# Cross-attention, windowed self-attention with feed-forward layers, and a mixture of experts

A Trainium2 kernel in raw Bass, and a series of changes to it. Each change is traced through the code, then its result is given.

Each pass handles two sequences, one per slot, in four tiles of 128 rows. Every compute engine's work for a slot is a generator of steps, and `in_turn` interleaves the two slots by `TURNS`. PE fills three `act_psum` and four `dve_psum` banks in a counted order; the Scalar and Vector engines empty them in that order under `act_filled`, `act_emptied`, `dve_filled` and `dve_emptied`. Each softmax of `local_attention_steps` and `cross_attention_steps` runs in two halves of four heads, counted by `peak_ready`, `exp_done` and `rinv_ready`, with the Pool engine scaling the low half of `prob` and the Vector engine the high half. The experts accumulate in the single bank `moe_psum`, which the slots use one after the other, and SP makes the shifted copies and stores the result.

## The inputs

The reference program's inputs, by name, type and shape:

~~~text
x: float32 [4, 512, 128]
ctx_1024: float32 [4, 154, 128]
g_xattn: float32 [2]
g_ffn: float32 [2]
L0_xattn_Wq: float32 [128, 128]
L0_xattn_bq: float32 [128]
L0_xattn_Wk: float32 [128, 128]
L0_xattn_bk: float32 [128]
L0_xattn_Wv: float32 [128, 128]
L0_xattn_bv: float32 [128]
L0_ffn_wqkv: float32 [2, 128, 1536]
L0_ffn_q_scale: float32 [2, 64]
L0_ffn_k_scale: float32 [2, 64]
L0_ffn_wo: float32 [2, 512, 128]
L0_ffn_ln_g: float32 [2, 128]
L0_ffn_ln_b: float32 [2, 128]
L0_ffn_w1: float32 [2, 128, 682]
L0_ffn_b1: float32 [2, 682]
L0_ffn_w2: float32 [2, 341, 128]
L0_ffn_b2: float32 [2, 128]
L1_xattn_qkv_w: float32 [384, 128]
L1_xattn_qkv_b: float32 [384]
L1_xattn_sa_out_w: float32 [128, 128]
L1_xattn_sa_out_b: float32 [128]
L1_xattn_in_proj_w: float32 [384, 128]
L1_xattn_in_proj_b: float32 [384]
L1_xattn_mha_out_w: float32 [128, 128]
L1_xattn_mha_out_b: float32 [128]
L1_xattn_lin1_w: float32 [512, 128]
L1_xattn_lin1_b: float32 [512]
L1_xattn_lin2_w: float32 [128, 512]
L1_xattn_lin2_b: float32 [128]
L1_xattn_ln1_g: float32 [128]
L1_xattn_ln1_b: float32 [128]
L1_xattn_ln2_g: float32 [128]
L1_xattn_ln2_b: float32 [128]
L1_xattn_ln3_g: float32 [128]
L1_xattn_ln3_b: float32 [128]
L1_ffn_router_w: float32 [128, 64]
L1_ffn_router_b: float32 [64]
L1_ffn_w1: float32 [64, 128, 32]
L1_ffn_b1: float32 [64, 32]
L1_ffn_w2: float32 [64, 32, 128]
L1_ffn_b2: float32 [64, 128]
L1_ffn_sw1: float32 [2, 128, 256]
L1_ffn_sb1: float32 [2, 256]
L1_ffn_sw2: float32 [2, 256, 128]
L1_ffn_sb2: float32 [2, 128]
~~~

## The kernel

This version passes the check below. Parts that the changes do not touch are left out, as marked.

~~~python
from contextlib import ExitStack
import numpy as np
import concourse.bass as bass
from concourse import mybir
ALU = mybir.AluOpType
ACT = mybir.ActivationFunctionType
AX = mybir.AxisListType
F32 = mybir.dt.float32
BF16 = mybir.dt.bfloat16
BATCH, SEQ, D = 4, 512, 128
P = 128
TILES = SEQ // P
SLOTS = (0, 1)
CTX = 154
CH = CTX // 2
LAYERS, HEADS, DH, WINDOW = 2, 8, 64, 64
INNER = HEADS * DH
KEYS = P + WINDOW
HID = int(D * 4 * 2 / 3)
HID_W = [min(P, HID - m * P) for m in range(-(-HID // P))]
CA_HEADS, CA_DH = 8, 16
FF = 512
EXPERTS, TOPK, EXP_H = 64, 8, 32
ROUTED = EXPERTS * EXP_H // P
SHARED = 4
EPS = 1e-5
MASKED = -1.0e30
LOWEST = -3.0e38
ACT_BANKS, DVE_BANKS = 3, 4
HALF = HEADS // 2
LN_XATTN, LN_OUTER, LN_FF, LN_TGT, LN_1, LN_2, LN_3, LN_MOE = 0, 1, (2, 3), 4, 5, 6, 7, 8
CHUNKS = ROUTED + SHARED
PER_STEP = 2
STEPS = 8 + LAYERS * (1 + 2 * TILES + 1 + 2 * TILES + 2 + 5) + 7 + 2 * TILES + 2 + 7 + 4 + (CHUNKS + 2) // PER_STEP + 1
LEAD = 14
TOGETHER = 8
TURNS = [0, 1] * TOGETHER + [0, 0, 1] * LEAD + [0, 1] * (STEPS - TOGETHER - 2 * LEAD) + [1] * LEAD
SM_FIRST = 0
def sm_local(l, t):
    return 1 + TILES * l + t
def sm_cross(t):
    return 1 + TILES * LAYERS + t
def half_done(number, g):
    return 2 * number + g
def layout(names):
    at, out = 0, {}
    for name, w in names:
        out[name] = (at, w)
        at += w
    return out, at
COLS, N_COLS = layout([
# ... lines 52 to 54 left out
ROWS, N_ROWS = layout([
# ... lines 56 to 75 left out
def band_masks():
    i = np.arange(P)[:, None]
    j = np.arange(KEYS)[None, :] - WINDOW
    band = np.where((j <= i) & (j >= i - WINDOW), 0.0, MASKED)
    first = np.where(j < 0, MASKED, band)
    return np.stack([first, band], 1).reshape(P, 2 * KEYS).astype(np.float32)
def expert_selector():
    sel = np.zeros((EXPERTS, ROUTED, P), np.float32)
    for c in range(ROUTED):
        for j in range(P):
            sel[c * (P // EXP_H) + j // EXP_H, c, j] = 1.0
    return np.concatenate([sel, sel], 0).reshape(2 * EXPERTS, ROUTED * P)
def build(nc, a, out):
    ctx = ExitStack()
    with ctx:
        def sb(name, shape, dt=F32):
            return ctx.enter_context(nc.sbuf_tensor(name, shape, dt))
        def per_slot(name, shape, dt=F32):
            return [sb(f"{name}{u}", shape, dt) for u in SLOTS]
        def sem(name):
            return ctx.enter_context(nc.semaphore(name))
# ... lines 97 to 169 left out
        def route_view(u, k, n):
            return v_loc[u][:, k, 0:n]
# ... lines 172 to 182 left out
        def flat(t):
            return t[:].rearrange("p t d -> p (t d)")
        def col(name, k=0, n=P):
            at, _ = COLS[name]
            return cols[0:n, at + k:at + k + 1]
        def row(name, k=0, w=D, n=P):
            at, _ = ROWS[name]
            return rows[0:n, at + k * w:at + k * w + w]
        act_psum = [ctx.enter_context(nc.psum_tensor(f"act_psum{i}", [P, 512], F32)) for i in range(ACT_BANKS)]
        dve_psum = [ctx.enter_context(nc.psum_tensor(f"dve_psum{i}", [P, 512], F32)) for i in range(DVE_BANKS)]
        moe_psum = ctx.enter_context(nc.psum_tensor("moe_psum", [P, 512], F32))
# ... lines 194 to 199 left out
        def loop_sem(name):
            s = sem(name)
            loop_sem_numbers.append(s.num)
            return s
        def slot_sems(name):
            return [loop_sem(f"{name}{u}") for u in SLOTS]
        act_filled, act_emptied = loop_sem("act_filled"), loop_sem("act_emptied")
        dve_filled, dve_emptied = loop_sem("dve_filled"), loop_sem("dve_emptied")
        act_chain, dve_chain, pool_chain = loop_sem("act_chain"), loop_sem("dve_chain"), loop_sem("pool_chain")
        x_loaded, ctx_loaded = slot_sems("x_loaded"), slot_sems("ctx_loaded")
        ln_stats, ln_rstd, ln_done = slot_sems("ln_stats"), slot_sems("ln_rstd"), slot_sems("ln_done")
        peak_ready, exp_done = slot_sems("peak_ready"), slot_sems("exp_done")
        probs_lo_ready, probs_hi_ready = slot_sems("probs_lo_ready"), slot_sems("probs_hi_ready")
        sq_ready, sumsq_ready, rnorm_ready = slot_sems("sq_ready"), slot_sems("sumsq_ready"), slot_sems("rnorm_ready")
        partner_ready, turned_ready, k_ready = slot_sems("partner_ready"), slot_sems("turned_ready"), slot_sems("k_ready")
        own_ready, rinv_ready = slot_sems("own_ready"), slot_sems("rinv_ready")
        res_ready, shift_done = slot_sems("res_ready"), slot_sems("shift_done")
        diag_ready, diag_exp = slot_sems("diag_ready"), slot_sems("diag_exp")
        logit_ready, expw_ready, cw_ready = slot_sems("logit_ready"), slot_sems("expw_ready"), slot_sems("cw_ready")
        moe_filled, moe_emptied = loop_sem("moe_filled"), loop_sem("moe_emptied")
        x_stored = slot_sems("x_stored")
        with nc.Block() as block:
# ... lines 222 to 249 left out
            def _(act):
                act.wait_ge(small_loaded, 8 * 16)
                at, _ = ROWS["gates"]
                nc.scalar.activation(gate[:], rows[:, at:at + 4], ACT.Tanh).then_inc(gate_made, 1)
# ... lines 254 to 284 left out
        def one_pass(i_pass, block):
            act_item, dve_item = {}, {}
            def in_turn(slot_steps):
                steps = [slot_steps(u) for u in SLOTS]
                for u in TURNS:
                    next(steps[u])
                assert all(next(step, "done") == "done" for step in steps)
            @block.tensor
            def _(pe):
                def act_bank(name):
                    n = len(act_item)
                    act_item[name] = n
                    if n >= ACT_BANKS:
                        pe.wait_ge(act_emptied, n - ACT_BANKS + 1)
                    return act_psum[n % ACT_BANKS]
                def dve_bank(name):
                    n = len(dve_item)
                    dve_item[name] = n
                    if n >= DVE_BANKS:
                        pe.wait_ge(dve_emptied, n - DVE_BANKS + 1)
                    return dve_psum[n % DVE_BANKS]
                def transpose_tiles(name, src, u):
                    bank = act_bank(name)
                    for t in range(TILES):
                        last = nc.tensor.transpose(bank[:, t * P:(t + 1) * P], src[u][:, t, :], ident[:])
                    last.then_inc(act_filled, 1)
                def transpose_norm(name, ln, u):
                    pe.wait_ge(ln_done[u], ln + 1)
                    transpose_tiles(name, nrm, u)
                def local_attention_steps(l, u):
                    attn_w = wqkv[:, l, :]
                    def project_qk(t):
                        h = hTs[u][:, WINDOW + t * P:WINDOW + (t + 1) * P]
                        for k in range(2):
                            bank = act_bank(("qk", l, t, u, k))
                            nc.tensor.matmul(bank[:], h, attn_w[:, k * INNER:(k + 1) * INNER], start=True, stop=True)\
                              .then_inc(act_filled, 1)
                    def project_v(j):
                        n = P if j < TILES else WINDOW
                        bank = act_bank(("v_loc", l, j, u))
                        nc.tensor.matmul(bank[0:n, :], hTs[u][:, j * P:j * P + n], attn_w[:, 2 * INNER:3 * INNER],
                                         start=True, stop=True).then_inc(act_filled, 1)
                    def turn(t, u):
                        pe.wait_ge(turned_ready[u], TILES * l + t + 1)
# ... lines 329 to 334 left out
                        for c in range(INNER // P):
                            last = nc.tensor.transpose(bank[:, c * P:(c + 1) * P], turned[u][:, 1, c * P:(c + 1) * P], ident[:])
                        last.then_inc(dve_filled, 1)
                    def scores(t, u):
                        if t == 0:
                            pe.wait_ge(act_emptied, act_item["qT", l, TILES - 1, u] + 1)
                            pe.wait_ge(dve_emptied, dve_item["kT", l, TILES - 1, u] + 1)
                        for g in range(2):
                            for odd in range(2):
                                bank = dve_bank(("s_local", l, t, u, g, odd))
                                for i in range(2):
                                    c = 2 * g + i
                                    half = slice(DH * odd, DH * odd + DH)
                                    last = nc.tensor.matmul(bank[:, i * KEYS:(i + 1) * KEYS], qT[u][half, c, t * P:(t + 1) * P],
                                                            kT[u][half, c, t * P:t * P + KEYS], start=True, stop=True)
                                last.then_inc(dve_filled, 1)
                    def turn_probs(t, u):
                        for g in range(2):
                            pe.wait_ge((probs_lo_ready, probs_hi_ready)[g][u], sm_local(l, t))
                            bank = dve_bank(("pta", l, t, u, g))
                            for i in range(4):
                                last = nc.tensor.transpose(bank[:, i * P:(i + 1) * P], prob[u][:, 4 * g + i, 0:P], ident[:])
                            last.then_inc(dve_filled, 1)
                            bank = act_bank(("ptb", l, t, u, g))
                            for i in range(4):
                                last = nc.tensor.transpose(bank[0:WINDOW, i * P:(i + 1) * P], prob[u][:, 4 * g + i, P:KEYS], ident[:])
                            last.then_inc(act_filled, 1)
                    def mix_values(t, u):
                        pe.wait_ge(dve_emptied, dve_item["pta", l, t, u, 1] + 1)
                        pe.wait_ge(act_emptied, act_item["ptb", l, t, u, 1] + 1)
                        bank = act_bank(("oT", l, t, u))
# ... lines 366 to 371 left out
                    def project_out(t, u):
                        pe.wait_ge(act_emptied, act_item["oT", l, t, u] + 1)
                        bank = dve_bank(("attn_out", l, t, u))
                        for c in range(INNER // P):
                            last = nc.tensor.matmul(bank[:, 0:D], oT[u][:, c, :], wo[:, l, c, :],
                                                    start=(c == 0), stop=(c == INNER // P - 1))
                        last.then_inc(dve_filled, 1)
                    pe.wait_ge(act_emptied, act_item["hTs", l, u] + 1)
                    for t in range(TILES):
# ... lines 381 to 396 left out
                        if n >= 1:
                            project_out(n - 1, u)
                        if n < TILES:
                            turn_probs(n, u)
                        yield
                def cross_attention_steps(u):
                    def ca_scores(t, u):
                        if t == 0:
                            pe.wait_ge(act_emptied, act_item["q_ca", u, 1] + 1)
                        for j in range(4):
                            bank = dve_bank(("s_ca", t, u, j))
                            for c in range(2):
                                part = slice(32 * j, 32 * j + 32)
                                last = nc.tensor.matmul(bank[:, c * CTX:(c + 1) * CTX], qT[u][part, c, t * P:(t + 1) * P],
                                                        kcT[u][part, c, :], start=True, stop=True)
                            last.then_inc(dve_filled, 1)
                    def ca_turn_probs(t, u):
                        for g in range(2):
                            pe.wait_ge((probs_lo_ready, probs_hi_ready)[g][u], sm_cross(t))
                            for j, bank, filled in ((0, dve_bank(("pta_ca", t, u, g)), dve_filled),
                                                    (1, act_bank(("ptb_ca", t, u, g)), act_filled)):
                                for i in range(4):
                                    last = nc.tensor.transpose(bank[0:CH, i * P:(i + 1) * P],
                                                               prob[u][:, 4 * g + i, j * CH:(j + 1) * CH], ident[:])
                                last.then_inc(filled, 1)
                    def ca_mix(t, u):
                        pe.wait_ge(dve_emptied, dve_item["pta_ca", t, u, 1] + 1)
                        pe.wait_ge(act_emptied, act_item["ptb_ca", t, u, 1] + 1)
                        bank = act_bank(("oT_ca", t, u))
                        for h in range(CA_HEADS):
                            j, c = divmod(h, 2)
                            part = slice(32 * j, 32 * j + 32)
                            v = slice(c * P + 32 * j, c * P + 32 * j + 32)
                            for k, pt in enumerate((pta, ptb)):
                                last = nc.tensor.matmul(bank[part, c * P:(c + 1) * P], v_ctx[u][:, k, v], pt[u][0:CH, h, :],
                                                        start=(k == 0), stop=(k == 1))
                        last.then_inc(act_filled, 1)
                    def ca_project_out(t, u):
                        pe.wait_ge(act_emptied, act_item["oT_ca", t, u] + 1)
                        bank = dve_bank(("ca_out", t, u))
                        for c in range(2):
                            last = nc.tensor.matmul(bank[:, 0:D], oT[u][:, c, :], w_cao[:, c, :], start=(c == 0), stop=(c == 1))
                        last.then_inc(dve_filled, 1)
                    for n in range(TILES + 1):
                        if n >= 1:
                            ca_mix(n - 1, u)
                        if n < TILES:
                            ca_scores(n, u)
                        yield
                        if n >= 1:
                            ca_project_out(n - 1, u)
                        if n < TILES:
                            ca_turn_probs(n, u)
                        yield
                def expert_hidden(u, c):
                    bank = act_bank(("moe_h", u, c))
                    w = w_m1[:, c * P:(c + 1) * P] if c < ROUTED else w_s1[:, c - ROUTED, :]
                    nc.tensor.matmul(bank[:], w, hT[u][:], start=True, stop=True).then_inc(act_filled, 1)
                    if c < ROUTED:
                        if c == 0:
                            pe.wait_ge(dve_emptied, dve_item["cwT_lo", u] + 1)
                        bank = dve_bank(("moe_w", u, c))
                        nc.tensor.matmul(bank[:], sel[:, c, :], cwT_hm[u], start=True, stop=False)
                        nc.tensor.matmul(bank[:], sel[0:EXPERTS, c, :], cwT_lo[u], start=False, stop=True)\
                          .then_inc(dve_filled, 1)
                def expert_out(u, c):
                    if c < ROUTED:
                        pe.wait_ge(dve_emptied, dve_item["moe_w", u, c] + 1)
                    else:
                        pe.wait_ge(act_emptied, act_item["moe_h", u, c] + 1)
# ... lines 467 to 470 left out
                def slot_steps(u):
# ... lines 472 to 636 left out
                    for c in range(CHUNKS + 2):
# ... lines 638 to 641 left out
                        if c == CHUNKS + 1:
                            pe.wait_ge(act_emptied, act_item["cwT", u] + 1)
                            nc.tensor.matmul(moe_psum[:], b_m2[:], cwT[u], start=False, stop=True).then_inc(moe_filled, 1)
                        if c % PER_STEP == PER_STEP - 1:
                            yield
                    pe.wait_ge(moe_emptied, u + 1)
                    bank = dve_bank(("moe_out", u))
                    for t in range(TILES):
                        last = nc.tensor.transpose(bank[:, t * P:(t + 1) * P], qT[u][:, 0, t * P:(t + 1) * P], ident[:])
                    last.then_inc(dve_filled, 1)
                    yield
                in_turn(slot_steps)
            @block.scalar
            def _(act):
                taken = [0]
                def filled(name):
                    n = act_item[name]
                    assert n == taken[0], name
                    taken[0] += 1
                    act.wait_ge(act_filled, n + 1)
                    return act_psum[n % ACT_BANKS]
                def copy_bank(name, dst, bias=None, scale=1.0, n=P, w=SEQ):
                    bank = filled(name)
                    if bias is None:
                        nc.scalar.copy(dst, bank[0:n, 0:w]).then_inc(act_emptied, 1)
                    else:
                        nc.scalar.activation(dst, bank[0:n, 0:w], ACT.Identity, bias=bias, scale=scale).then_inc(act_emptied, 1)
                def exponentials(u, number, tiles, width, scale_of):
                    act.wait_ge(peak_ready[u], number + 1)
                    for i in range(tiles):
                        last = nc.scalar.activation(prob[u][:, i, 0:width], prob[u][:, i, 0:width], ACT.Exp,
                                                    bias=nbias[u][:, i:i + 1], scale=scale_of(i), accum_out=sums[u][:, i:i + 1])
                    last.then_inc(exp_done[u], 1)
                def exponentials_by_halves(u, number, width, scale_of):
                    for g in range(2):
                        act.wait_ge(peak_ready[u], half_done(number, g))
                        for i in range(HALF * g, HALF * g + HALF):
                            last = nc.scalar.activation(prob[u][:, i, 0:width], prob[u][:, i, 0:width], ACT.Exp,
                                                        bias=nbias[u][:, i:i + 1], scale=scale_of(i), accum_out=sums[u][:, i:i + 1])
                        last.then_inc(exp_done[u], 1)
                def local_attention_steps(l, u):
# ... lines 683 to 688 left out
                        nc.scalar.activation(partner[u], raw[u], ACT.Square).then_inc(sq_ready[u], 1)
                    def take_v(j):
                        n = P if j < TILES else WINDOW
                        copy_bank(("v_loc", l, j, u), v_loc[u][0:n, j, :], n=n)
                    def take_turned(t, u):
                        bank = filled(("qT", l, t, u))
                        nc.scalar.copy(qT[u][:, :, t * P:(t + 1) * P], bank[:].rearrange("p (c q) -> p c q", q=P))\
                          .then_inc(act_emptied, 1)
                    def exp_local(t, u):
                        exponentials_by_halves(u, sm_local(l, t), KEYS, lambda i: rnorm[u][:, t, i:i + 1])
                    def take_ptb(t, u):
                        for g in range(2):
                            copy_bank(("ptb", l, t, u, g), ptb[u][0:WINDOW, 4 * g:4 * g + 4, :].rearrange("p t q -> p (t q)"), n=WINDOW)
                    def take_out(t, u):
                        copy_bank(("oT", l, t, u), hT[u][:])
                    for t in range(TILES):
                        take_qk(t)
                        if t >= 1:
                            take_turned(t - 1, u)
# ... lines 708 to 716 left out
                            take_out(n - 1, u)
                        if n < TILES:
                            exp_local(n, u)
                        yield
                        if n < TILES:
                            take_ptb(n, u)
                        yield
                def cross_attention_steps(u):
                    def ca_exp(t, u):
                        exponentials_by_halves(u, sm_cross(t), CTX, lambda i: CA_DH ** -0.5)
                    def ca_take_ptb(t, u):
                        for g in range(2):
                            copy_bank(("ptb_ca", t, u, g), ptb[u][0:CH, 4 * g:4 * g + 4, :].rearrange("p t q -> p (t q)"), n=CH)
                    def ca_take_out(t, u):
                        copy_bank(("oT_ca", t, u), hT[u][:, 0:2 * P], w=2 * P)
                    for n in range(TILES + 1):
                        if n >= 1:
                            ca_take_out(n - 1, u)
                        if n < TILES:
                            ca_exp(n, u)
                        yield
                        if n < TILES:
                            ca_take_ptb(n, u)
                        yield
                def expert_hidden(u, c):
                    bank = filled(("moe_h", u, c))
                    if c < ROUTED:
                        if c >= 3:
                            act.wait_ge(dve_emptied, dve_item["moe_w", u, c - 3] + 1)
                        dst, bias = hid[u][:, c % 3, :], col("moe_b1", c)
                    else:
                        dst, bias = weighed[u][:, c % 3, :], col("sb1", c - ROUTED)
                    nc.scalar.activation(dst, bank[:], ACT.Silu, bias=bias).then_inc(act_emptied, 1)
                def slot_steps(u):
# ... lines 751 to 802 left out
                    for m in range(FF // P):
                        bank = filled(("lin1", m, u))
                        nc.scalar.activation(qT[u][:, m, :], bank[:], ACT.Relu, bias=col("lin1_b", m)).then_inc(act_emptied, 1)
                    yield
                    yield
# ... lines 808 to 831 left out
            def _(dve):
                taken = [0]
                links = [0]
                def filled(name):
                    n = dve_item[name]
                    assert n == taken[0], name
                    taken[0] += 1
                    dve.wait_ge(dve_filled, n + 1)
                    return dve_psum[n % DVE_BANKS]
                def link(ins):
                    links[0] += 1
                    ins.then_inc(dve_chain, 1)
                    dve.wait_ge(dve_chain, links[0])
                def norm_stats(src, u):
                    for t in range(TILES):
                        last = nc.vector.bn_stats(stats[u][:, t, :], src[u][:, t, :])
                    link(last)
                    for t in range(TILES):
                        last = nc.vector.bn_aggr(mv[u][:, t, :], stats[u][:, t, :])
                    last.then_inc(ln_stats[u], 1)
                def norm_apply(ln, src, dst, u):
                    dve.wait_ge(ln_rstd[u], ln + 1)
                    for t in range(TILES):
                        last = nc.vector.tensor_scalar(dst[u][:, t, :], src[u][:, t, :], mv[u][:, t, 0:1], rstd[u][:, t:t + 1],
                                                       ALU.subtract, ALU.mult)
                    last.then_inc(ln_done[u], 1)
                def divide(u, number, width):
                    for g in range(2):
                        some = slice(HALF * g, HALF * g + HALF)
                        dve.wait_ge(exp_done[u], half_done(number, g))
                        nc.vector.reciprocal(rinv[u][:, some], sums[u][:, some]).then_inc(rinv_ready[u], 1)
                    dve.wait_ge(rinv_ready[u], half_done(number, 1))
                    some = prob[u][:, HALF:, 0:width]
                    nc.vector.tensor_tensor(some, some, rinv[u][:, HALF:].unsqueeze(2).to_broadcast([P, HALF, width]),
                                            ALU.mult).then_inc(probs_hi_ready[u], 1)
                def mask_and_peak(bank, at, width, mask, u, i):
                    return nc.vector.tensor_tensor_reduce(out=prob[u][:, i, 0:width], in0=bank[:, at:at + width], in1=mask,
                                                          scale=1.0, scalar=LOWEST, op0=ALU.add, op1=ALU.max,
                                                          accum_out=peak[u][:, i:i + 1])
                def reciprocal_sums(u, number, n):
                    dve.wait_ge(exp_done[u], number + 1)
                    nc.vector.reciprocal(rinv[u][:, 0:n], sums[u][:, 0:n]).then_inc(rinv_ready[u], 1)
                def local_attention_steps(l, u):
                    def sum_squares(t, u):
                        dve.wait_ge(sq_ready[u], TILES * l + t + 1)
                        nc.vector.tensor_reduce(sumsq[u][:, t, :], partner[u].rearrange("p a (h d) -> p (a h) d", d=DH),
                                                AX.X, ALU.add).then_inc(sumsq_ready[u], 1)
                    def rotate_own(t, u):
                        heads = "p a (h d) -> p a h d"
                        nc.vector.tensor_tensor(turned[u].rearrange(heads, d=DH), raw[u].rearrange(heads, d=DH),
                                                tab_a[:, l, t, :, :].unsqueeze(2).to_broadcast([P, 2, HEADS, DH]), ALU.mult)\
                          .then_inc(own_ready[u], 1)
                    def add_partner(t, u):
                        dve.wait_ge(own_ready[u], TILES * l + t + 1)
                        dve.wait_ge(partner_ready[u], TILES * l + t + 1)
                        halves = "p a (h s d) -> p (a h) s d"
                        own, other = (v.rearrange(halves, s=2, d=DH // 2) for v in (turned[u], partner[u]))
                        nc.vector.tensor_tensor(own, own, other[:, :, ::-1, :], ALU.add).then_inc(turned_ready[u], 1)
                    def take_k(t, u):
                        bank = filled(("kT", l, t, u))
                        nc.vector.tensor_copy(kT[u][:, :, WINDOW + t * P:WINDOW + (t + 1) * P],
                                              bank[:].rearrange("p (c q) -> p c q", q=P)).then_inc(dve_emptied, 1)
                    def take_scores(t, u):
                        mask = masks[:, 0 if t == 0 else 1, :]
                        for g in range(2):
                            for odd in range(2):
# ... lines 898 to 900 left out
                                last.then_inc(dve_emptied, 1)
                            dve.wait_ge(dve_emptied, dve_item["s_local", l, t, u, g, 1] + 1)
                            if t == 0:
                                dve.wait_ge(rnorm_ready[u], TILES * (l + 1))
# ... lines 905 to 908 left out
                    def take_pta(t, u):
                        for g in range(2):
                            bank = filled(("pta", l, t, u, g))
                            nc.vector.tensor_copy(pta[u][:, 4 * g:4 * g + 4, :].rearrange("p t q -> p (t q)"), bank[:])\
                              .then_inc(dve_emptied, 1)
                    def add_attention(t, u):
                        bank = filled(("attn_out", l, t, u))
                        nc.vector.tensor_tensor(y[u][:, t, :], bank[:, 0:D], y[u][:, t, :], ALU.add).then_inc(dve_emptied, 1)
# ... lines 917 to 929 left out
                            divide(u, sm_local(l, n), KEYS)
                        yield
                        if n >= 1:
                            add_attention(n - 1, u)
                        if n < TILES:
                            take_pta(n, u)
                        yield
                def cross_attention_steps(u):
                    def ca_take_scores(t, u):
                        for g in range(2):
                            for j in (2 * g, 2 * g + 1):
                                bank = filled(("s_ca", t, u, j))
                                for c in range(2):
                                    last = mask_and_peak(bank, c * CTX, CTX, no_mask[:], u, 2 * j + c)
                                last.then_inc(dve_emptied, 1)
                            dve.wait_ge(dve_emptied, dve_item["s_ca", t, u, 2 * g + 1] + 1)
                            some = slice(HALF * g, HALF * g + HALF)
                            nc.vector.tensor_scalar(nbias[u][:, some], peak[u][:, some], -CA_DH ** -0.5, None, ALU.mult)\
                              .then_inc(peak_ready[u], 1)
                    def ca_take_pta(t, u):
                        for g in range(2):
                            bank = filled(("pta_ca", t, u, g))
                            nc.vector.tensor_copy(pta[u][0:CH, 4 * g:4 * g + 4, :].rearrange("p t q -> p (t q)"), bank[0:CH, :])\
                              .then_inc(dve_emptied, 1)
                    def ca_add(t, u):
                        if t == 0:
                            dve.wait_ge(res_ready[u], LAYERS + 2)
                        bank = filled(("ca_out", t, u))
                        nc.vector.tensor_tensor(y[u][:, t, :], bank[:, 0:D], res[u][:, t, :], ALU.add).then_inc(dve_emptied, 1)
                    for n in range(TILES + 1):
                        if n < TILES:
                            ca_take_scores(n, u)
                            divide(u, sm_cross(n), CTX)
                        yield
                        if n >= 1:
                            ca_add(n - 1, u)
                        if n < TILES:
                            ca_take_pta(n, u)
                            yield
# ... lines 969 to 986 left out
                def weigh(u, c):
                    bank = filled(("moe_w", u, c))
                    dve.wait_ge(act_emptied, act_item["moe_h", u, c] + 1)
                    nc.vector.tensor_tensor(weighed[u][:, c % 3, :], bank[:], hid[u][:, c % 3, :], ALU.mult).then_inc(dve_emptied, 1)
                def slot_steps(u):
                    dve.wait_ge(x_loaded[u], 16)
# ... lines 993 to 995 left out
                    nc.vector.tensor_tensor(v_ctx[u][:, :, 0:D], bank[0:CH, 0:2 * D].rearrange("p (j n) -> p j n", j=2),
                                            row("bv", n=CH).unsqueeze(1).to_broadcast([CH, 2, D]), ALU.add).then_inc(dve_emptied, 1)
                    norm_apply(LN_XATTN, x, nrm, u)
                    yield
                    yield
                    yield
                    for t in range(TILES):
                        bank = filled(("s_first", u, t))
                        mask_and_peak(bank, 0, CTX, no_mask[:], u, t).then_inc(dve_emptied, 1)
                    dve.wait_ge(dve_emptied, dve_item["s_first", u, TILES - 1] + 1)
                    nc.vector.tensor_scalar(nbias[u][:, 0:TILES], peak[u][:, 0:TILES], -D ** -0.5, None, ALU.mult)\
# ... lines 1007 to 1095 left out
                    nc.vector.tensor_tensor(flat(y[u]), bank[:], flat(res[u]), ALU.add).then_inc(dve_emptied, 1)
                    dve.wait_ge(dve_emptied, dve_item["lin2", u] + 1)
                    norm_stats(y, u)
                    yield
# ... lines 1100 to 1109 left out
                    nc.vector.tensor_tensor(logit[u], bank[:, 0:TILES * EXPERTS].rearrange("p (t e) -> p t e", t=TILES),
                                            row("router_b", 0, EXPERTS).unsqueeze(1).to_broadcast([P, TILES, EXPERTS]), ALU.add)\
                      .then_inc(dve_emptied, 1)
                    dve.wait_ge(dve_emptied, dve_item["logits", u] + 1)
                    link(nc.vector.tensor_reduce(rsmall[u][:, 0, :], logit[u], AX.X, ALU.max))
                    nc.vector.tensor_tensor(logit[u], logit[u], rsmall[u][:, 0, :].unsqueeze(2).to_broadcast([P, TILES, EXPERTS]),
# ... lines 1116 to 1135 left out
            def _(pool):
                links = [0]
                def link(ins):
                    links[0] += 1
                    ins.then_inc(pool_chain, 1)
                    pool.wait_ge(pool_chain, links[0])
                def norm_rstd(ln, u):
                    pool.wait_ge(ln_stats[u], ln + 1)
                    link(nc.gpsimd.tensor_scalar(rstd[u][:], mv[u][:, :, 1], EPS, None, ALU.add))
                    nc.gpsimd.tensor_tensor(rstd[u][:], rstd[u][:], neg_half[:, 0:TILES], ALU.pow).then_inc(ln_rstd[u], 1)
                def add_bias(u, bias):
                    nc.gpsimd.tensor_tensor(res[u][:], y[u][:], bias.unsqueeze(1).to_broadcast([P, TILES, D]), ALU.add)\
                      .then_inc(res_ready[u], 1)
                def scale_norm(ln, u, gain, bias):
                    pool.wait_ge(ln_done[u], ln + 1)
                    link(nc.gpsimd.tensor_tensor(res[u][:], nrm[u][:], gain.unsqueeze(1).to_broadcast([P, TILES, D]), ALU.mult))
                    nc.gpsimd.tensor_tensor(res[u][:], res[u][:], bias.unsqueeze(1).to_broadcast([P, TILES, D]), ALU.add)\
                      .then_inc(res_ready[u], 1)
                def divide(u, number, width):
                    pool.wait_ge(rinv_ready[u], half_done(number, 0))
                    some = prob[u][:, 0:HALF, 0:width]
                    nc.gpsimd.tensor_tensor(some, some, rinv[u][:, 0:HALF].unsqueeze(2).to_broadcast([P, HALF, width]), ALU.mult)\
                      .then_inc(probs_lo_ready[u], 1)
                def attention_steps(u, numbers, width):
                    for number in numbers:
                        divide(u, number, width)
                        yield
                        yield
                    yield
                def rest_for(steps):
                    for _ in range(steps):
                        yield
                def slot_steps(u):
                    norm_rstd(LN_XATTN, u)
                    yield
                    yield from rest_for(5)
                    norm_rstd(LN_OUTER, u)
                    yield
                    yield from rest_for(1)
                    for l in range(LAYERS):
                        def partners(t, u):
                            pool.wait_ge(sumsq_ready[u], TILES * l + t + 1)
                            heads = "p a (h d) -> p a h d"
                            nc.gpsimd.tensor_tensor(partner[u].rearrange(heads, d=DH), raw[u].rearrange(heads, d=DH),
                                                    tab_b[:, l, t, :, :].unsqueeze(2).to_broadcast([P, 2, HEADS, DH]), ALU.mult)\
                              .then_inc(partner_ready[u], 1)
                            link(nc.gpsimd.tensor_scalar(rnorm[u][:, t, :], sumsq[u][:, t, :], 1e-24, None, ALU.max))
                            nc.gpsimd.tensor_tensor(rnorm[u][:, t, :], rnorm[u][:, t, :], neg_half[:], ALU.pow).then_inc(rnorm_ready[u], 1)
                        def normalise_k(t, u):
                            pool.wait_ge(turned_ready[u], TILES * l + t + 1)
                            pool.wait_ge(rnorm_ready[u], TILES * l + t + 1)
                            k = turned[u][:, 1, :].rearrange("p (h d) -> p h d", d=DH)
                            nc.gpsimd.tensor_tensor(k, k, rnorm[u][:, t, HEADS:].unsqueeze(2).to_broadcast([P, HEADS, DH]), ALU.mult)\
                              .then_inc(k_ready[u], 1)
                        yield
                        for t in range(TILES):
                            partners(t, u)
                            yield
                            normalise_k(t, u)
                            yield
                        yield
                        yield from attention_steps(u, [sm_local(l, t) for t in range(TILES)], KEYS)
                        yield
                        pool.wait_ge(dve_emptied, dve_item["attn_out", l, TILES - 1, u] + 1)
                        add_bias(u, row("b2", l))
                        norm_rstd(LN_FF[l], u)
                        yield
                        yield from rest_for(3)
                        if l == LAYERS - 1:
                            norm_rstd(LN_TGT, u)
                        yield
                    pool.wait_ge(ln_done[u], LN_TGT + 1)
                    add_bias(u, row("sa_out_b"))
                    yield
                    yield from rest_for(2)
                    norm_rstd(LN_1, u)
                    yield
                    scale_norm(LN_1, u, row("ln1_g"), res1_b[:])
                    yield
                    yield from rest_for(2)
                    yield from attention_steps(u, [sm_cross(t) for t in range(TILES)], CTX)
                    norm_rstd(LN_2, u)
                    yield
                    scale_norm(LN_2, u, row("ln2_g"), res2_b[:])
                    yield
                    yield from rest_for(2)
                    norm_rstd(LN_3, u)
                    yield
                    scale_norm(LN_3, u, g3[:], b3[:])
                    yield
# ... lines 1226 to 1230 left out
            def _(sp):
                def of_slot(dram, u):
                    return dram.rearrange("(i u) n d -> u i n d", u=len(SLOTS))[u][bass.ds(i_pass, 1)]
# ... lines 1234 to 1239 left out
                for l in range(LAYERS):
                    for u in SLOTS:
                        sp.wait_ge(dve_emptied, dve_item["attn_out", l, TILES - 1, u] + 1)
                        sp.dma_start(shifted[u][:, :, 0:half], y[u][:, :, 0:half]).then_inc(shift_done[u], 16)
                        for lo, hi in ((0, 112), (112, P - 1)):
                            sp.dma_start(shifted[u][lo + 1:hi + 1, :, half:D], y[u][lo:hi, :, half:D]).then_inc(shift_done[u], 16)
                        sp.dma_start(shifted[u][0:1, 1:TILES, half:D], y[u][P - 1:P, 0:TILES - 1, half:D])\
                          .then_inc(shift_done[u], 16)
                for u in SLOTS:
                    sp.wait_ge(dve_emptied, dve_item["moe_out", u] + 1)
                    sp.dma_start(of_slot(out, u).rearrange("b (t p) d -> p (b t) d", p=P), y[u][:])\
                      .then_inc(x_stored[u], 16)
# ... lines 1252 to 1257 left out
def kernel(**inputs):
# ... lines 1259 to 1264 left out
    def column(*vs):
        out = []
        for v in vs:
            v = v.reshape(-1)
            n = -(-v.size // P) * P
            out.append(_np.concatenate([v, _np.zeros(n - v.size, v.dtype)]).reshape(-1, P).T)
        return _np.concatenate(out, 1)
    def spread(w):
        out = _np.zeros(w.shape[:-1] + (2, 4, 2 * CA_DH), w.dtype)
        out[..., :CA_DH] = _np.swapaxes(w.reshape(w.shape[:-1] + (4, 2, CA_DH)), -3, -2)
        return out.reshape(w.shape[:-1] + (2 * P,))
    in_w, in_b = i["L1_xattn_in_proj_w"], i["L1_xattn_in_proj_b"]
    b1 = i["L0_ffn_b1"]
    cols = {
        "bq": [i["L0_xattn_bq"]], "bk": [i["L0_xattn_bk"]], "ln_g": list(i["L0_ffn_ln_g"]), "ln_b": list(i["L0_ffn_ln_b"]),
        "b1a": [b1[l, :HID] for l in range(LAYERS)], "b1g": [b1[l, HID:] for l in range(LAYERS)],
        "bv_sa": [i["L1_xattn_qkv_b"][2 * D:]], "ln1_g": [i["L1_xattn_ln1_g"]], "ln1_b": [i["L1_xattn_ln1_b"]],
        "ln2_g": [i["L1_xattn_ln2_g"]], "ln2_b": [i["L1_xattn_ln2_b"]], "bq_ca": [spread(in_b[:D])],
        "bk_ca": [spread(in_b[D:2 * D])], "lin1_b": [i["L1_xattn_lin1_b"]], "moe_b1": [i["L1_ffn_b1"]],
# ... lines 1284 to 1309 left out
    for name, v in arrays.items():
        v = _np.ascontiguousarray(v)
        fed[f"in_{name}_dram"] = v
        aps[name] = nc.dram_tensor(f"in_{name}_dram", v.shape, _mybir.dt.from_np(v.dtype), kind="ExternalInput").ap()
    out = nc.dram_tensor("out_0_dram", (BATCH, SEQ, D), _mybir.dt.float32, kind="ExternalOutput").ap()
# ... lines 1315 to 1318 left out
~~~

## The check

Each version is built for the chip and then run in the instruction-level simulator with its race detector on. The run must end, and the outputs must be finite and agree with the reference within bounds. A version can fail by a data race (a PSUM bank conflict among them), a semaphore race, a deadlock, NaN or inf, wrong values, a read of memory that it has not written, or a refusal by the build. The simulator fills memory that was never written with NaN and refuses most reads of bytes that still belong to an earlier tile.

## Change 1, to the kernel above

~~~diff
--- before.py
+++ after.py
@@ -33,7 +33,7 @@
 PER_STEP = 2
 STEPS = 8 + LAYERS * (1 + 2 * TILES + 1 + 2 * TILES + 2 + 5) + 7 + 2 * TILES + 2 + 7 + 4 + (CHUNKS + 2) // PER_STEP + 1
 LEAD = 14
-TOGETHER = 8
+TOGETHER = 2
 TURNS = [0, 1] * TOGETHER + [0, 0, 1] * LEAD + [0, 1] * (STEPS - TOGETHER - 2 * LEAD) + [1] * LEAD
 SM_FIRST = 0
 def sm_local(l, t):
@@ -209,7 +209,7 @@
         x_loaded, ctx_loaded = slot_sems("x_loaded"), slot_sems("ctx_loaded")
         ln_stats, ln_rstd, ln_done = slot_sems("ln_stats"), slot_sems("ln_rstd"), slot_sems("ln_done")
         peak_ready, exp_done = slot_sems("peak_ready"), slot_sems("exp_done")
-        probs_lo_ready, probs_hi_ready = slot_sems("probs_lo_ready"), slot_sems("probs_hi_ready")
+        probs_ready = slot_sems("probs_ready")
         sq_ready, sumsq_ready, rnorm_ready = slot_sems("sq_ready"), slot_sems("sumsq_ready"), slot_sems("rnorm_ready")
         partner_ready, turned_ready, k_ready = slot_sems("partner_ready"), slot_sems("turned_ready"), slot_sems("k_ready")
         own_ready, rinv_ready = slot_sems("own_ready"), slot_sems("rinv_ready")
@@ -350,7 +350,7 @@
                                 last.then_inc(dve_filled, 1)
                     def turn_probs(t, u):
                         for g in range(2):
-                            pe.wait_ge((probs_lo_ready, probs_hi_ready)[g][u], sm_local(l, t))
+                            pe.wait_ge(probs_ready[u], half_done(sm_local(l, t), g) - 1)
                             bank = dve_bank(("pta", l, t, u, g))
                             for i in range(4):
                                 last = nc.tensor.transpose(bank[:, i * P:(i + 1) * P], prob[u][:, 4 * g + i, 0:P], ident[:])
@@ -412,7 +412,7 @@
                             last.then_inc(dve_filled, 1)
                     def ca_turn_probs(t, u):
                         for g in range(2):
-                            pe.wait_ge((probs_lo_ready, probs_hi_ready)[g][u], sm_cross(t))
+                            pe.wait_ge(probs_ready[u], half_done(sm_cross(t), g) - 1)
                             for j, bank, filled in ((0, dve_bank(("pta_ca", t, u, g)), dve_filled),
                                                     (1, act_bank(("ptb_ca", t, u, g)), act_filled)):
                                 for i in range(4):
@@ -860,10 +860,10 @@
                         some = slice(HALF * g, HALF * g + HALF)
                         dve.wait_ge(exp_done[u], half_done(number, g))
                         nc.vector.reciprocal(rinv[u][:, some], sums[u][:, some]).then_inc(rinv_ready[u], 1)
-                    dve.wait_ge(rinv_ready[u], half_done(number, 1))
-                    some = prob[u][:, HALF:, 0:width]
-                    nc.vector.tensor_tensor(some, some, rinv[u][:, HALF:].unsqueeze(2).to_broadcast([P, HALF, width]),
-                                            ALU.mult).then_inc(probs_hi_ready[u], 1)
+                        dve.wait_ge(rinv_ready[u], half_done(number, g))
+                        half = prob[u][:, some, 0:width]
+                        nc.vector.tensor_tensor(half, half, rinv[u][:, some].unsqueeze(2).to_broadcast([P, HALF, width]),
+                                                ALU.mult).then_inc(probs_ready[u], 1)
                 def mask_and_peak(bank, at, width, mask, u, i):
                     return nc.vector.tensor_tensor_reduce(out=prob[u][:, i, 0:width], in0=bank[:, at:at + width], in1=mask,
                                                           scale=1.0, scalar=LOWEST, op0=ALU.add, op1=ALU.max,
@@ -1151,17 +1151,6 @@
                     link(nc.gpsimd.tensor_tensor(res[u][:], nrm[u][:], gain.unsqueeze(1).to_broadcast([P, TILES, D]), ALU.mult))
                     nc.gpsimd.tensor_tensor(res[u][:], res[u][:], bias.unsqueeze(1).to_broadcast([P, TILES, D]), ALU.add)\
                       .then_inc(res_ready[u], 1)
-                def divide(u, number, width):
-                    pool.wait_ge(rinv_ready[u], half_done(number, 0))
-                    some = prob[u][:, 0:HALF, 0:width]
-                    nc.gpsimd.tensor_tensor(some, some, rinv[u][:, 0:HALF].unsqueeze(2).to_broadcast([P, HALF, width]), ALU.mult)\
-                      .then_inc(probs_lo_ready[u], 1)
-                def attention_steps(u, numbers, width):
-                    for number in numbers:
-                        divide(u, number, width)
-                        yield
-                        yield
-                    yield
                 def rest_for(steps):
                     for _ in range(steps):
                         yield
@@ -1194,8 +1183,7 @@
                             normalise_k(t, u)
                             yield
                         yield
-                        yield from attention_steps(u, [sm_local(l, t) for t in range(TILES)], KEYS)
-                        yield
+                        yield from rest_for(2 * TILES + 2)
                         pool.wait_ge(dve_emptied, dve_item["attn_out", l, TILES - 1, u] + 1)
                         add_bias(u, row("b2", l))
                         norm_rstd(LN_FF[l], u)
@@ -1213,7 +1201,7 @@
                     scale_norm(LN_1, u, row("ln1_g"), res1_b[:])
                     yield
                     yield from rest_for(2)
-                    yield from attention_steps(u, [sm_cross(t) for t in range(TILES)], CTX)
+                    yield from rest_for(2 * TILES + 1)
                     norm_rstd(LN_2, u)
                     yield
                     scale_norm(LN_2, u, row("ln2_g"), res2_b[:])
~~~

The change gives both halves of the division in `divide` to the Vector engine under one semaphore `probs_ready`, replaces the Pool engine's attention steps with `rest_for`, and sets `TOGETHER` to 2. Two things are to be checked: whether each wait on `probs_ready` passes only after its half of `prob` is scaled, and whether every engine's `slot_steps` stays aligned under the new `TURNS`.

`SM_FIRST` = 0 takes one increment of `exp_done` and `rinv_ready`, so half g of softmax `number` brings each to `2 * number + g`. `divide` waits for that `exp_done`, writes `rinv[u][:, some]`, waits for that `rinv_ready`, scales `half` and adds 1 to `probs_ready`. Half g of number 1 is increment 1 + g, and in general half g is increment `half_done(number, g) - 1`. PE waits for exactly this: 1 and 2 for `sm_local(0, 0)`, then 17 and 18 for `sm_cross(0)` after eight local tiles gave 16. The Vector engine alone does the counting, in queue order, so each value names its half.

The removed Pool steps yielded 2 per tile plus one, 9; with the extra `yield` that makes 10, which `rest_for(2 * TILES + 2)` keeps. The cross case keeps 9. `STEPS` is 98: slot 0 gets 2 + 28 + 68, slot 1 gets 2 + 14 + 68 + 14. The lead is still 14, so slot 0's step 98, with its `moe_emptied` wait, precedes slot 1's expert steps 87 to 97 in PE's queue.

Verdict: it passes the check.

Result: the version passed the check.

## Change 2, to the kernel above

This one passes the check and is taken as given; a later change starts from it.

~~~diff
--- before.py
+++ after.py
@@ -1271,7 +1271,7 @@
         return _np.concatenate(out, 1)
     def spread(w):
         out = _np.zeros(w.shape[:-1] + (2, 4, 2 * CA_DH), w.dtype)
-        out[..., :CA_DH] = _np.swapaxes(w.reshape(w.shape[:-1] + (4, 2, CA_DH)), -3, -2)
+        out[..., :CA_DH] = w.reshape(w.shape[:-1] + (2, 4, CA_DH))
         return out.reshape(w.shape[:-1] + (2 * P,))
     in_w, in_b = i["L1_xattn_in_proj_w"], i["L1_xattn_in_proj_b"]
     b1 = i["L0_ffn_b1"]
~~~

## Change 3, to the kernel above

~~~diff
--- before.py
+++ after.py
@@ -695,7 +695,7 @@
                         nc.scalar.copy(qT[u][:, :, t * P:(t + 1) * P], bank[:].rearrange("p (c q) -> p c q", q=P))\
                           .then_inc(act_emptied, 1)
                     def exp_local(t, u):
-                        exponentials_by_halves(u, sm_local(l, t), KEYS, lambda i: rnorm[u][:, t, i:i + 1])
+                        exponentials(u, sm_local(l, t), HEADS, KEYS, lambda i: rnorm[u][:, t, i:i + 1])
                     def take_ptb(t, u):
                         for g in range(2):
                             copy_bank(("ptb", l, t, u, g), ptb[u][0:WINDOW, 4 * g:4 * g + 4, :].rearrange("p t q -> p (t q)"), n=WINDOW)
@@ -723,7 +723,7 @@
                         yield
                 def cross_attention_steps(u):
                     def ca_exp(t, u):
-                        exponentials_by_halves(u, sm_cross(t), CTX, lambda i: CA_DH ** -0.5)
+                        exponentials(u, sm_cross(t), CA_HEADS, CTX, lambda i: CA_DH ** -0.5)
                     def ca_take_ptb(t, u):
                         for g in range(2):
                             copy_bank(("ptb_ca", t, u, g), ptb[u][0:CH, 4 * g:4 * g + 4, :].rearrange("p t q -> p (t q)"), n=CH)
~~~

The change makes `exp_local` and `ca_exp` call `exponentials`, with one wait and one increment per tile, instead of `exponentials_by_halves`. Two things are to be checked: whether the wait for `number + 1` on `peak_ready` covers both halves of `nbias` and `prob` for that tile, and whether `exp_done` reaches every `half_done` value that `divide` waits for.

`half_done` is `2 * number + g`, so `peak_ready[u]` counts halves. The first softmax leaves it at 1. For the first local tile, `sm_local(0, 0)` = 1, it becomes 2 when heads 0 to 3 have their `nbias` and 3 when heads 4 to 7 have theirs, the two values that `exponentials_by_halves` awaited. `exponentials` waits for `number + 1` = 2 and then runs i = 0 to 7. At i = 4 the Scalar engine reads `prob[u][:, 4, 0:192]` and `nbias[u][:, 4:5]`, which the Vector engine writes in its g = 1 round, after the increment to 2. Nothing orders that write before this read.

`exp_done[u]` now rises once per tile, from 1 to 2, while `divide` waits for 2 and then 3. The next increment stands behind `take_ptb`, whose second bank waits for PE, which waits for `probs_hi_ready`, which follows the wait for 3. That circle is a second fault. It closes only after the eighth activation has raised `exp_done` to 2, so the unordered read at i = 4 is met first: a data race on `prob`.

Verdict: it fails with a data race.

Result: the version failed with a data race.

~~~text
RaceCondition: Single-core race (core 0)
READ(work0) without proper synchronization with prior op WRITE(work0) which is DVE instruction #131, but this READ is only synchronized with DVE instructions through #130.
Prior Instruction I-3546 : DVE TENSOR_TENSOR_REDUCE_ADD_MAX wait:S[dve_filled]>=22 out=[dt.float32@work0_set+768:[[3072, 128], [1, 192]], dt.float32@peak0_set+4:[[8, 128], [1, 1]]] in=[dt.float32@dve_psum1_set:[[512, 128], [1, 192]], dt.float32@masks_set:[[384, 128], [1, 192]], -300000000000000000000000000000000000000, 1] isa_opcode=174 verify=True op_name=TENSOR_TENSOR_REDUCE_ADD_MAX rd1_en=True subdim=0 shape=CustomDveShape.TTSS imm2=0.0 row=1 perf_max=0 stateful=False 
[cut]
~~~

## Change 4, on top of change 1

~~~diff
--- before.py
+++ after.py
@@ -33,7 +33,7 @@
 PER_STEP = 2
 STEPS = 8 + LAYERS * (1 + 2 * TILES + 1 + 2 * TILES + 2 + 5) + 7 + 2 * TILES + 2 + 7 + 4 + (CHUNKS + 2) // PER_STEP + 1
 LEAD = 14
-TOGETHER = 2
+TOGETHER = 8
 TURNS = [0, 1] * TOGETHER + [0, 0, 1] * LEAD + [0, 1] * (STEPS - TOGETHER - 2 * LEAD) + [1] * LEAD
 SM_FIRST = 0
 def sm_local(l, t):
@@ -695,7 +695,7 @@
                         nc.scalar.copy(qT[u][:, :, t * P:(t + 1) * P], bank[:].rearrange("p (c q) -> p c q", q=P))\
                           .then_inc(act_emptied, 1)
                     def exp_local(t, u):
-                        exponentials_by_halves(u, sm_local(l, t), KEYS, lambda i: rnorm[u][:, t, i:i + 1])
+                        exponentials(u, sm_local(l, t), HEADS, KEYS, lambda i: rnorm[u][:, t, i:i + 1])
                     def take_ptb(t, u):
                         for g in range(2):
                             copy_bank(("ptb", l, t, u, g), ptb[u][0:WINDOW, 4 * g:4 * g + 4, :].rearrange("p t q -> p (t q)"), n=WINDOW)
~~~

The change sets `TOGETHER` to 8 and makes `exp_local` call `exponentials`, while `ca_exp` keeps `exponentials_by_halves`. Two things are to be checked: whether the increments of `exp_done` reach the `half_done` values awaited in `divide` for local and cross attention, and whether the single `peak_ready` wait in `exponentials` covers all eight columns of `nbias` that it reads.

`exp_done[u]` stands at 1 after the first softmax. `exponentials` adds one per local tile, while `divide` waits for `half_done(1, 0)` = 2 and then `half_done(1, 1)` = 3 in the first. The Scalar engine's next increment lies behind `take_ptb`; its second bank needs PE's transposes, PE waits for `probs_ready` at 2, and that increment follows the Vector engine's wait for 3. That is a circle. The cross tiles are short too: eight local tiles leave 9, and `sm_cross(0)` = 9 asks for 18 and 19.

`peak_ready[u]` also counts halves: 1 from the first softmax, 2 after the g = 0 round of the first local tile, 3 after g = 1. The single wait is for `number + 1` = 2, which covers columns 0 to 3 of `nbias`. The loop goes on to i = 4 and reads `prob[u][:, 4, 0:192]`, written by the Vector engine's `mask_and_peak` in the g = 1 round, with no wait between.

The circle needs `exp_done` at 2, which comes after the eighth activation, so the fifth one's unordered read is reached first and is a data race.

Verdict: it fails with a data race.

Result: the version failed with a data race.

~~~text
RaceCondition: Single-core race (core 0)
READ(work0) without proper synchronization with prior op WRITE(work0) which is DVE instruction #131, but this READ is only synchronized with DVE instructions through #130.
Prior Instruction I-3554 : DVE TENSOR_TENSOR_REDUCE_ADD_MAX wait:S[dve_filled]>=22 out=[dt.float32@work0_set+768:[[3072, 128], [1, 192]], dt.float32@peak0_set+4:[[8, 128], [1, 1]]] in=[dt.float32@dve_psum1_set:[[512, 128], [1, 192]], dt.float32@masks_set:[[384, 128], [1, 192]], -300000000000000000000000000000000000000, 1] isa_opcode=174 verify=True op_name=TENSOR_TENSOR_REDUCE_ADD_MAX rd1_en=True subdim=0 shape=CustomDveShape.TTSS imm2=0.0 row=1 perf_max=0 stateful=False 
[cut]
~~~

## Change 5, on top of change 2

~~~diff
--- before.py
+++ after.py
@@ -403,13 +403,14 @@
                     def ca_scores(t, u):
                         if t == 0:
                             pe.wait_ge(act_emptied, act_item["q_ca", u, 1] + 1)
-                        for j in range(4):
-                            bank = dve_bank(("s_ca", t, u, j))
-                            for c in range(2):
-                                part = slice(32 * j, 32 * j + 32)
-                                last = nc.tensor.matmul(bank[:, c * CTX:(c + 1) * CTX], qT[u][part, c, t * P:(t + 1) * P],
-                                                        kcT[u][part, c, :], start=True, stop=True)
-                            last.then_inc(dve_filled, 1)
+                        for c in range(2):
+                            for k in range(2):
+                                bank = dve_bank(("s_ca", t, u, c, k))
+                                for i in range(2):
+                                    part = slice(32 * (2 * k + i), 32 * (2 * k + i) + 32)
+                                    last = nc.tensor.matmul(bank[:, i * CTX:(i + 1) * CTX], qT[u][part, c, t * P:(t + 1) * P],
+                                                            kcT[u][part, c, :], start=True, stop=True)
+                                last.then_inc(dve_filled, 1)
                     def ca_turn_probs(t, u):
                         for g in range(2):
                             pe.wait_ge((probs_lo_ready, probs_hi_ready)[g][u], sm_cross(t))
@@ -936,14 +937,14 @@
                         yield
                 def cross_attention_steps(u):
                     def ca_take_scores(t, u):
-                        for g in range(2):
-                            for j in (2 * g, 2 * g + 1):
-                                bank = filled(("s_ca", t, u, j))
-                                for c in range(2):
-                                    last = mask_and_peak(bank, c * CTX, CTX, no_mask[:], u, 2 * j + c)
+                        for c in range(2):
+                            for k in range(2):
+                                bank = filled(("s_ca", t, u, c, k))
+                                for i in range(2):
+                                    last = mask_and_peak(bank, i * CTX, CTX, no_mask[:], u, 4 * c + 2 * k + i)
                                 last.then_inc(dve_emptied, 1)
-                            dve.wait_ge(dve_emptied, dve_item["s_ca", t, u, 2 * g + 1] + 1)
-                            some = slice(HALF * g, HALF * g + HALF)
+                            dve.wait_ge(dve_emptied, dve_item["s_ca", t, u, c, 1] + 1)
+                            some = slice(HALF * c, HALF * c + HALF)
                             nc.vector.tensor_scalar(nbias[u][:, some], peak[u][:, some], -CA_DH ** -0.5, None, ALU.mult)\
                               .then_inc(peak_ready[u], 1)
                     def ca_take_pta(t, u):
~~~

The change regroups the cross-attention scores into banks keyed by `c` and `k`, and stores each head's scores at index `4 * c + 2 * k + i` of `prob`. Two things are to be checked: whether two matmuls reading different `part` rows may write one `s_ca` bank without conflict, and whether the `divmod(h, 2)` in `ca_mix` selects the `v_ctx` columns matching `prob` index `h`.

The first new bank is c = 0, k = 0. Its i = 0 matmul takes `part` 0 to 31 of `kcT` and `qT` and writes columns 0 to 153; its i = 1 matmul takes `part` 32 to 63 and writes columns 154 to 307. Both write all 128 partitions, and 308 fp32 values are 1232 bytes, one bank. The version it starts from kept one `part` per bank. Operands of 32 rows starting at partitions 0 and 32 are different row tiles, which the array runs concurrently. The Trainium skill's PSUM page says that different row tiles may not access one bank at the same time, that software must order them, and that a collision at four or more columns is an error. Between the two matmuls stands no wait; `last.then_inc(dve_filled, 1)` is only on the second. The second matmul conflicts with the first.

`prob` index is now `4 * c + j` with j = 2k + i, but `ca_mix` still uses `divmod(h, 2)`. Index 1 holds block 0, part 1, and meets the `v_ctx` columns of block 1, part 0. That would give wrong values, visible only in the output, long after the bank conflict.

Verdict: it fails with a data race.

Result: the version failed with a data race.

~~~text
PsumBankConflict: PSUM bank conflict (core 0): PE WRITE(dve_psum1) and the earlier PE WRITE(dve_psum1) both use PSUM bank 4, partitions 0-31, and nothing orders them: the earlier instruction is PE instruction #1030 and engine PE is only synchronized with PE instructions through #1009. PSUM collision: two Tensor Engine matmuls from different row tiles (stationary operands at SBUF partitions 0 and 32, tiling mode 32x128) write the same PSUM bank quadrant (partitions 0-127 and 0-127) without ordering. The PE array runs different row tiles of one tiling mode concurrently; on trn2 this is NRT error 1004 (PSUM_COLLISION) at 4 or more fp32 columns per matmul and silently wrong sums at 1-2 columns. Order the two with a semaphore wait, or put them on different banks. (neuron-cc's scheduler fences such pairs, in a pass concourse does not run; Tile serializes the accesses to each PSUM bank.)
[cut]
~~~

## Change 6, on top of change 1

This one passes the check and is taken as given; later changes start from it.

~~~diff
--- before.py
+++ after.py
@@ -33,7 +33,7 @@
 PER_STEP = 2
 STEPS = 8 + LAYERS * (1 + 2 * TILES + 1 + 2 * TILES + 2 + 5) + 7 + 2 * TILES + 2 + 7 + 4 + (CHUNKS + 2) // PER_STEP + 1
 LEAD = 14
-TOGETHER = 2
+TOGETHER = 0
 TURNS = [0, 1] * TOGETHER + [0, 0, 1] * LEAD + [0, 1] * (STEPS - TOGETHER - 2 * LEAD) + [1] * LEAD
 SM_FIRST = 0
 def sm_local(l, t):
~~~

## Change 7, on top of change 6

~~~diff
--- before.py
+++ after.py
@@ -33,7 +33,7 @@
 PER_STEP = 2
 STEPS = 8 + LAYERS * (1 + 2 * TILES + 1 + 2 * TILES + 2 + 5) + 7 + 2 * TILES + 2 + 7 + 4 + (CHUNKS + 2) // PER_STEP + 1
 LEAD = 14
-TOGETHER = 0
+TOGETHER = 8
 TURNS = [0, 1] * TOGETHER + [0, 0, 1] * LEAD + [0, 1] * (STEPS - TOGETHER - 2 * LEAD) + [1] * LEAD
 SM_FIRST = 0
 def sm_local(l, t):
~~~

The change sets `TOGETHER` from 0 to 8, so that both slots alternate for eight steps each before `TURNS` builds slot 0's lead. Two things are to be checked: whether slot 1 starts accumulating in `moe_psum` only after slot 0's result has been read out, and whether `filled` takes banks in the order `act_item` and `dve_item` record under the new `TURNS`.

`STEPS` is 98, and PE's last yields are printed: the loop over `CHUNKS + 2` = 22 yields 11 times, steps 87 to 97, and step 98 begins with `pe.wait_ge(moe_emptied, u + 1)`. Under the new `TURNS` slot 0 stands at 8 + 28 = 36 and slot 1 at 8 + 14 = 22 when the lead is complete. The 62 alternating pairs bring them to 98 and 84, and `[1] * LEAD` gives slot 1 its steps 85 to 98. Slot 0's wait for `moe_emptied` at 1 therefore precedes slot 1's step 87 in PE's queue, and no matmul of slot 1 reaches `moe_psum` before it.

`act_item` and `dve_item` number banks in the order PE asks for them in this same `TURNS`. In the second step of local round n, PE runs `project_out(n - 1)` and `turn_probs(n)`; the Vector engine runs `add_attention(n - 1)` and `take_pta(n)`, the Scalar engine `take_ptb(n)`. Filling and taking fall in one step there, so the interleaving reorders both sides together and `n == taken[0]` holds for these banks. PE's reuse waits, `n - DVE_BANKS + 1` and `n - ACT_BANKS + 1`, follow the same numbers.

Verdict: it passes the check.

Result: the version passed the check.
